# A change to a kernel

A Trainium2 kernel in raw Bass. Each change is traced through the code before it is run; then its result is given, and at the end why.

## The inputs

The reference program's inputs, by name, type and shape:

~~~text
x: float32 [4, 512, 512]
fside_BxS2xS2_0: float32 [4, 512, 512]
ctx_1024: float32 [4, 512, 256]
L0_attn_q_weight: float32 [512, 512]
L0_attn_k_weight: float32 [512, 512]
L0_attn_v_weight: float32 [512, 512]
L0_attn_o_weight: float32 [512, 512]
L0_attn_q_bias: float32 [512]
L0_attn_k_bias: float32 [512]
L0_attn_v_bias: float32 [512]
L0_attn_o_bias: float32 [512]
L0_ffn_router_w: float32 [8, 512]
L0_ffn_w1: float32 [2048, 512]
L0_ffn_b1: float32 [2048]
L0_ffn_w2: float32 [512, 2048]
L0_ffn_b2: float32 [512]
~~~

## The kernel

This version passes the check below. Parts that the changes do not touch are left out, as marked.

~~~python
from contextlib import ExitStack
import concourse.bass as bass
from concourse import mybir
F32, BF16, F16, U32 = mybir.dt.float32, mybir.dt.bfloat16, mybir.dt.float16, mybir.dt.uint32
ALU, ACT, AX = mybir.AluOpType, mybir.ActivationFunctionType, mybir.AxisListType
RMAX = bass.bass_isa.ReduceOp.max
P = 128
B, S, D = 4, 512, 512
T = B * S
NT = T // P
CT = D // P
HEADS, DH = 32, 16
CHUNK = 64
NC = T // CHUNK
GH = 4
NG = HEADS // GH
NI = B * NG
KB = S // P
QMAX = 7.0
ROUND = 12582912.0
TWO_ONES = 1.0 + 0x3F80 / 2.0 ** 23
LN_EPS = 1e-5
W_TOP, H_TOP = 2.0 ** 14, 2.0 ** 15
X_NORM = 23.0
HALVES = ((0, 0), (0, 1), (1, 0))
E, CAP, FF = 8, 128, 2048
SLOTS = E * CAP
ST = SLOTS // P
FT = FF // P
FFH = D // 2
EPS = 1e-6
Q8 = 127.0
RING = 4
MROW = 96
Q_PARTS = (0, 0, 0, 1, 1, 2)
K_PARTS = (0, 1, 2, 0, 1, 0)
class Own:
    def __init__(self, eng, sem):
        self.eng, self.sem, self.n = eng, sem, 0
    def __call__(self, ins):
        self.n += 1
        ins.then_inc(self.sem, 1)
        self.eng.wait_ge(self.sem, self.n)
def decoder_kernel(nc, x, fside, ctxw, wq, wk, wv, wo, bq, bk, bv, bo, router, w1, b1, w2, b2, out):
    ctx = ExitStack()
    with ctx:
        def sb(name, shape, dt=F32):
            return ctx.enter_context(nc.sbuf_tensor(name, shape, dt))
        def sem(name):
            return ctx.enter_context(nc.semaphore(name))
        def dram(name, shape, dt=F32):
            return nc.dram_tensor(name, shape, dt, kind="Internal").ap()
        slab = [sb(f"slab{i}", [P, 8192]) for i in range(5)]
        X = slab[0][:, :].rearrange("p (t d) -> p t d", d=D)
        HT = slab[1][:, :].rearrange("p (b c t) -> p b c t", b=B, c=CT)
        QT = slab[2][:, 0:4096].bitcast(BF16).rearrange("p (b c t) -> p b c t", b=B, c=CT)
        QTF = slab[2][:, 0:4096].bitcast(BF16)
        XF = [slab[2][:, 4096:6144], slab[2][:, 6144:8192], slab[1][:, 6144:8192]]
        SPLIT = slab[1][:, 0:6144].bitcast(BF16).rearrange("p (r s t) -> p r s t", r=2, s=3)
        WT3 = slab[3][:, 0:6144].rearrange("p (m i o) -> p m i o", m=3, i=CT)
        WR = slab[4][:, 0:4096].rearrange("p (r o d) -> p r o d", r=2, o=CT)
        WI = slab[4][:, 4096:6144].bitcast(BF16).rearrange("p (r o d) -> p r o d", r=2, o=CT)
        WTMP = slab[4][:, 6144:8192].rearrange("p (o d) -> p o d", o=CT)
        V = slab[4][:, :].rearrange("p (b g k c) -> p b g k c", b=B, g=NG, k=KB)
        CBB = slab[3][:, :].rearrange("p (t d) -> p t d", d=D)
        QP = slab[2][:, 0:4096].bitcast(BF16).rearrange("p (r h q) -> p r h q", r=RING, h=GH)
        KP = slab[2][:, 4096:8192].bitcast(BF16).rearrange("p (r h q) -> p r h q", r=RING, h=GH)
        PROB = slab[3][:, :].rearrange("p (k h q) -> p k h q", k=KB, h=GH)
        CTX = slab[1][:, :].rearrange("p (g q) -> p g q", q=S)
        H2 = slab[1][:, :].rearrange("p (t d) -> p t d", d=D)
        DIN = (D, FFH)
        def tiles(n, lo, width, dt=F32):
            a = slab[n][:, lo:lo + (width * 4 if dt == F32 else width * 2)]
            a = a if dt == F32 else a.bitcast(dt)
            return a.rearrange("p (t d) -> p t d", t=4)
        def turned(n, lo, w):
            return slab[n][:, lo:lo + w * 2].bitcast(BF16).rearrange("p (i t) -> p i t", i=w // P)
        LSTEPS = 2 * B
        def chain(n):
            return n % 2
        def layer(n):
            return (n // 2) % 2
        def batch(n):
            return 2 * (n % 2) + n // 4
        def width(n):
            return DIN[layer(n)]
        OWN_SLAB = (2, 4)
        LW = [[tiles(3, 4096 * c + 2048 * a, DIN[a]) for a in range(2)] for c in range(2)]
        LA = [tiles(3, 4096 * c + 3072, FFH) for c in range(2)]
        LXQ = [[tiles(m, 0, w, BF16) for w in DIN] for m in OWN_SLAB]
        LWQ = [[tiles(m, 1024, w, BF16) for w in DIN] for m in OWN_SLAB]
        LXT = [[turned(m, 2048, w) for w in DIN] for m in OWN_SLAB]
        LWT = [[turned(m, 3072, w) for w in DIN] for m in OWN_SLAB]
        LXM, LWM = [slab[m][:, 2048:2560] for m in OWN_SLAB], [slab[m][:, 2560:3072] for m in OWN_SLAB]
        LH = [tiles(m, 4096, D) for m in OWN_SLAB]
        DIAG = [slab[m][:, 6144:7680].rearrange("p (a d) -> p a d", a=3) for m in OWN_SLAB]
        ROWW = [slab[m][:, 7680:8192] for m in OWN_SLAB]
        def xin(n):
            return H2[:, 4 * batch(n):4 * batch(n) + 4] if layer(n) == 0 else LA[chain(n)]
        WRAW1 = slab[2][:, :].rearrange("p (j d) -> p j d", d=D)
        WRAW2 = slab[1][:, :].rearrange("p (o f) -> p o f", o=CT)
        def halves(ap, n):
            return ap.bitcast(F16).rearrange("p (s n f) -> p s n f", s=2, n=n)
        W1T, W2T = halves(slab[3][:, :], CT), halves(slab[4][:, :], FT)
        XG = slab[2][:, 0:4096].rearrange("p (t d) -> p t d", d=D)
        XGT = halves(slab[2][:, 4096:8192], CT)
        HID = [halves(slab[n][:, :], FT) for n in range(2)]
        SPREAD = slab[4][:, 0:DH * P]
        DENS, RECIP = slab[4][:, 2048:2560], slab[4][:, 2560:3072]
        EARLY = NI - RING
        ROWS_A = (B - 1) * NG * GH
        WB = sb("WB", [P, 4, CT, D], BF16)
        WOT = sb("WOT", [P, CT, D])
        HB = sb("HB", [P, 4, D])
        SWV, SWO = sb("SWV", [P, D]), sb("SWO", [P, D])
        identf, ones = sb("identf", [P, P]), sb("ones", [P, P])
        identb = sb("identb", [P, P], BF16)
        CXS = HB[:, 0:2]
        VST = HB[:, 2:4].rearrange("p r (k h c) -> p r k h c", k=KB, h=GH)
        stats = sb("stats", [P, NT, 6])
        mv = sb("mv", [P, NT, 2])
        ve, rstd, half = sb("ve", [P, NT]), sb("rstd", [P, NT]), sb("half", [P, NT])
        sw, swi, wamax = sb("sw", [P, 4, CT]), sb("swi", [P, 4, CT]), sb("wamax", [P, CT])
        bcol = sb("bcol", [P, 2, CT])
        cbrow = sb("cbrow", [NC, D])
        small = {n: sb(n, [P, CT * NC]) for n in ("mx", "mn", "cbias", "cmax", "ind", "pw", "inv", "pws", "sc")}
        tm, tmaxb, s0, s0i = sb("tm", [P, NC]), sb("tmaxb", [P, NC]), sb("s0", [P, NC]), sb("s0i", [P, NC])
        s0col = sb("s0col", [P, NT])
        AQ, BQ = sb("AQ", [P, 2, CT, NC]), sb("BQ", [P, 2, CT, NC])
        NM = SWV[:, 144:144 + 16 * RING].rearrange("p (r n) -> p r n", r=RING)
        MS = SWV[:, 128:144].bitcast(BF16).rearrange("p (a s c) -> p a s c", a=2, s=2)
        MT = SWV[0:16, 0:128].bitcast(BF16).rearrange("p (a q) -> p a q", a=2)
        rnd = sb("rnd", [P, 2])
# ... lines 134 to 140 left out
        def route(*shape, dt=F32):
            n = 1
            for d in shape:
                n *= d
            words = n if dt != BF16 else n // 2
            a = wbf[:, at[0]:at[0] + words]
            at[0] += words
            if dt != F32:
                a = a.bitcast(dt)
            names = "abcd"[:len(shape)]
            return a.rearrange(f"p ({' '.join(names)}) -> p {' '.join(names)}",
                               **{k: v for k, v in zip(names[1:], shape[1:])}) if len(shape) > 1 else a
        tri, onesb = route(P, dt=BF16), route(P, dt=BF16)
        RWT = route(CT, 32)
        LG, PR = route(NT, E), route(NT, E)
        mxl = route(NT)
        TOP, IDX = route(NT, E), route(NT, E, dt=U32)
        idxf = route(2, NT)
        iota8 = route(E, dt=F32)
        OH = route(2 * NT, E)
        OHB = route(2 * NT, E, dt=BF16)
        CUMA, CUMB, TOT = route(2 * NT, E), route(2 * NT, E), route(2 * NT, E)
# ... lines 163 to 167 left out
        META = route(NT, 4)
        SMETA = route(ST, 4)
        sid = route(ST, dt=U32)
        RWRAW = route(D)
        LGT = route(S)
# ... lines 173 to 180 left out
        WBANK = (0, 1, 6, 7)
        b2row = WOT[:, 0]
        YR = WOT[:, 1:3]
        PS = ctx.enter_context(nc.psum_tensor("PS", [P, 8, 512], F32))
        WTRB = PS[:, 4:6, :].rearrange("p a b -> p (a b)").bitcast(BF16).rearrange("p (i o) -> p i o", i=CT)
        QKS = [dram(f"{n}_split", [3, NI, GH * DH, S], BF16) for n in "qk"]
        CVD = [dram(f"chunk_bias_rows{n}", [NC, D]) for n in range(2)]
        METAD = dram("slot_tokens", [SLOTS, 4])
        CBT = small["mn"][:, :].rearrange("p (c n) -> p c n", c=CT)
        DEN = dram("denominators", [NI * GH, S])
        BCN = B * CT * (S // CHUNK)
        def bc(ap):
            return ap.unsqueeze(2).broadcast_to([P, ap.shape[1], CHUNK])
        def by_chain(ap):
            return ap.rearrange("p (a b t) -> p a b t", a=2, b=2)
        def by_chunk(ap):
            return ap.rearrange("p (n k) -> p n k", k=CHUNK)
        def over_channels(ap):
            return ap[:, :].rearrange("p (b c n) -> p c b n", b=B, c=CT)
        Q_DVE, Q_ACT = 73, 22
        def quantised(lo, hi):
            a = slab[1][:, CHUNK * lo:CHUNK * hi]
            return a, by_chunk(a)
# ... lines 204 to 222 left out
        qk_in = [sem(f"qk_in{r}") for r in range(RING)]
        s_ready, s_free, ms_ready, mt_ready, mt_copied = (
            sem(n) for n in ("s_ready", "s_free", "ms_ready", "mt_ready", "mt_copied"))
        mrow_in = [sem("mrow_in0"), sem("mrow_in1")]
        st_ready, probs, vst_ready, pv_done, cx_copied = (
            sem(n) for n in ("st_ready", "probs", "vst_ready", "pv_done", "cx_copied"))
        cx_out = [sem("cx_out0"), sem("cx_out1")]
        den_in = [sem("den_in0"), sem("den_in1")]
        rd_ready, rb_mm = sem("rd_ready"), sem("rb_mm")
        norm_done = sem("norm_done")
        bo_in, o_mm, o_scaled, o_added, x1_done = (sem(n) for n in ("bo_in", "o_mm", "o_scaled", "o_added", "x1_done"))
        lw_in = [sem(f"lw_in{n}") for n in range(4)]
        l_max, l_maxt, l_ratio, l_root, l_diag, l_row, l_xs, l_scale, l_scaled, l_xq, l_wq, l_qt, l_rowt, l_out = (
            sem("l_" + n) for n in ("max", "maxt", "ratio", "root", "diag", "row", "xs", "scale", "scaled", "xq", "wq", "qt",
                                    "rowt", "out"))
        l_mm, l_h, l_silu, l_diagw = sem("l_mm"), sem("l_h"), sem("l_silu"), sem("l_diagw")
        x2_done, x2_out, w1_in, w2_in, b12_in, rw_in, meta_init = (
            sem(n) for n in ("x2_done", "x2_out", "w1_in", "w2_in", "b12_in", "rw_in", "meta_init"))
        lgt_ready, logit_tr, wt_tr, wt_out, rwt_ready, logit_mm, lg_ready, lg_exp = (
            sem(n) for n in ("lgt_ready", "logit_tr", "wt_tr", "wt_out", "rwt_ready", "logit_mm", "lg_ready", "lg_exp"))
        oh_ready, cum_ready, any_ready, rank_ready, dest_ready, meta_out, meta_in = (
            sem(n) for n in ("oh_ready", "cum_ready", "any_ready", "rank_ready", "dest_ready", "meta_out", "meta_in"))
        sid_ready, xg_zero = sem("sid_ready"), sem("xg_zero")
        xg_in = [sem(f"xg_in{t}") for t in range(ST)]
        sq_ready, b1_ready, f_top, f_scales, wt_lo, x_lo, gelu_done, hid_lo = (
            sem(n) for n in ("sq_ready", "b1_ready", "f_top", "f_scales", "wt_lo", "x_lo", "gelu_done", "hid_lo"))
        f1_mm, gelu_out, f2_mm, y_ready, y_out = (sem(n) for n in ("f1_mm", "gelu_out", "f2_mm", "y_ready", "y_out"))
        def steps(eng, body):
            for i in range(RING):
                body(i, i)
            with eng.Fori(1, NI // RING - 1) as n:
                for r in range(RING):
                    body(n * RING + r, r)
            for i in range(NI - RING, NI):
                body(i, i % RING)
        ORDER = [(0, 0), (1, 0), (0, 1), (1, 1), (2, 0), (2, 1), (3, 0), (3, 1)]
        DONE = {k: ORDER.index((k, 1)) for k in range(KB)}
        LEAD = [[("S", 1 + (2 * s + 4 + e) // 16, (2 * s + 4 + e) % 16) for e in range(2)]
                + [("M", 1, s // 4)] * (s % 4 == 3) for s in range(8)]
        TURN = [item for part in LEAD for item in part]
        SBANK = (0, 1, 7)
        NORM_BANKS = 3 * SBANK + (2, 3, 4, 5) + SBANK
        SPREADS = {1: 1, 2: 1, 3: 1, 5: 1, 6: 1, 7: 1}
        MTP = PS[0:16, SBANK[2], 0:64].bitcast(BF16)
        assert all(n % 3 == 2 for n, item in enumerate(TURN) if item[0] == "M") and len(TURN) % 3 == 0
        def norm_banks(k):
            return 4 if k < 3 else 2
        def v_bank(t):
            return 4 * (1 - t // 2 % 2) + t % 2
        def exists(j):
            return not isinstance(j, int) or 0 <= j < NI
        def turns(i, lo=0, hi=len(TURN)):
            for n in range(lo, hi):
                kind, ahead, m = TURN[n]
                if exists(i + ahead):
                    yield kind, i + ahead, m, n
        def wait(eng, semaphore, value):
            if not isinstance(value, int) or value > 0:
                eng.wait_ge(semaphore, value)
        block = ctx.enter_context(nc.Block())
        @block.sync
        def _(sp):
            weights = (wq, wk, wv, wo)
            def load_w(m):
                if m >= 2:
                    sp.dma_start(WR[:, m % 2], weights[m].rearrange("(o p) d -> p o d", p=P)).then_inc(w_in[m], 16)
                    return
                for g in range(2):
                    for h in range(GH):
                        sp.dma_start(WR[64 * g + h:64 * g + 64:GH, m % 2],
                                     weights[m].rearrange("(o g h j) d -> g h j o d", g=2, h=GH, j=DH)[g, h]
                                     ).then_inc(w_in[m], 16)
            def load_x(b):
                sp.dma_start(X[:, 4 * b:4 * b + 4], x[b].rearrange("(t p) d -> p t d", p=P)).then_inc(x_in[b], 16)
# ... lines 297 to 314 left out
            def load_qk(i, r):
                row = 0
                for count in (3, 2, 1):
                    for m, dst in enumerate((QP, KP)):
                        part = Q_PARTS[row // DH]
                        src = QKS[m][part:part + 1] if m == 0 else QKS[m][0:count]
                        src = src[:, bass.ds(i, 1)].rearrange("s a (j h) q -> (s a) j (h q)", h=GH)
                        if m == 0:
                            src = src.broadcast_to([count, DH, GH * S])
                        sp.dma_start(dst[row:row + DH * count, r].rearrange("p h q -> p (h q)"),
                                     src).then_inc(qk_in[r], 16)
                    row += DH * count
# ... lines 327 to 364 left out
            for n in range(LSTEPS):
                if n >= 4:
                    sp.wait_ge(l_wq, n - 3)
                src = (fside, ctxw)[layer(n)][batch(n)]
                sp.dma_start(LW[chain(n)][layer(n)], src.rearrange("(o p) d -> p o d", p=P)).then_inc(lw_in[n % 4], 16)
            sp.dma_start(RWRAW[0:E], router).then_inc(rw_in, 16)
            sp.dma_start(b1col[:, :], b1.rearrange("(j p) -> p j", p=P), allow_slow_non_contiguous=True).then_inc(b12_in, 16)
            sp.dma_start(b2row, b2.unsqueeze(0).broadcast_to([P, D])).then_inc(b12_in, 16)
            sp.wait_ge(x2_done, 3)
# ... lines 374 to 385 left out
        def _(pool):
# ... lines 387 to 394 left out
            def inv_std(lo, hi, k):
                pool.wait_ge(ve_ready, k)
                r, v, h = (by_chain(a[:, :])[:, :, lo:hi] for a in (rstd, ve, half))
                nc.gpsimd.tensor_tensor(r, v, h, ALU.pow).then_inc(rstd_ready, 1)
# ... lines 399 to 412 left out
            for k, v in enumerate((bq, bk)):
                for g in range(2):
                    for h in range(GH):
                        pool.dma_start(bcol[64 * g + h:64 * g + 64:GH, k],
                                       v.rearrange("(o g h j) -> g h j o", g=2, h=GH, j=DH)[g, h],
                                       allow_slow_non_contiguous=True).then_inc(bcol_in, 16)
            quantise(1)
            def third(k):
                pool.wait_ge(qk_m, k + 1)
                nc.gpsimd.tensor_tensor(SPLIT[:, k % 2, 2], XF[k % 3], SPLIT[:, k % 2, 1],
                                        ALU.subtract).then_inc(qk_l, 1)
# ... lines 424 to 433 left out
            def body(i, r):
                wait(pool, pv_done, KB * (i - 1))
                src = slab[4][:, bass.ds(i * (KB * 64), KB * 64)].rearrange("p (k h j) -> p k h j", k=KB, h=GH)
                for k in range(KB):
                    ins = nc.gpsimd.tensor_copy(VST[:, r % 2, k, :, 0:DH], src[:, k])
                ins.then_inc(vst_ready, 1)
                if isinstance(i, int) and i in (EARLY, EARLY + 1):
                    n = 64 * (i - EARLY)
                    nc.gpsimd.tensor_copy(SPREAD.rearrange("p (r j) -> p r j", j=DH)[:, n:n + 64],
                                          identf[:, n:n + 64].unsqueeze(2).broadcast_to([P, 64, DH])).then_inc(consts, 1)
# ... lines 444 to 446 left out
            for t in range(NT):
                pool.wait_ge(o_scaled, t + 1)
                nc.gpsimd.tensor_tensor(HB[:, t % 4], HB[:, t % 4], CBB[:, t], ALU.add).then_inc(o_added, 1)
            inv_std(0, 1, 2)
            own(nc.gpsimd.memset(ls[:, :], 0.5))
            def root(n):
                w = width(n) // P
                pool.wait_ge(l_ratio, n + 1)
                nc.gpsimd.tensor_tensor(lsi[:, 0:w], lr[:, 0:w], ls[:, 0:w], ALU.pow).then_inc(l_root, 1)
            def weight_diagonal(n):
                c = chain(n)
                pool.wait_ge(l_scale, n + 1)
                nc.gpsimd.tensor_tensor(DIAG[c][:, 2].rearrange("p (o q) -> p o q", q=P),
                                        identf[:, :].unsqueeze(1).broadcast_to([P, CT, P]),
                                        lsc[c][:, 1].unsqueeze(2).broadcast_to([P, CT, P]), ALU.mult).then_inc(l_diagw, 1)
            for n in range(LSTEPS):
                root(n)
# ... lines 464 to 480 left out
            def largest(k, lo, hi):
                own(nc.gpsimd.partition_all_reduce(ftop[:, lo:hi], fsum[:, lo:hi], P, RMAX))
                own(nc.gpsimd.tensor_scalar(froot[:, k:k + 1], ftop[:, lo:lo + 1], 1e-30, None, ALU.max))
                nc.gpsimd.tensor_tensor(froot[:, k:k + 1], froot[:, k:k + 1], half[:, 0:1], ALU.pow).then_inc(f_top, 1)
# ... lines 485 to 509 left out
        def _(dve):
# ... lines 511 to 513 left out
            def weight(m):
                dve.wait_ge(w_in[m], 16 if m >= 2 else 128)
                own(nc.vector.tensor_reduce(wamax[:, :], WR[:, m % 2], AX.X, ALU.max, apply_absolute_value=True))
                own(nc.vector.tensor_scalar(sw[:, m], wamax[:, :], 1.0 / QMAX, 1e-9, ALU.mult, ALU.max))
                nc.vector.reciprocal(swi[:, m], sw[:, m]).then_inc(sw_ready, 1)
            def statistics(lo, hi):
                for t in range(lo, hi):
                    ins = nc.vector.bn_stats(stats[:, t], X[:, t])
                own(ins)
            def moments(lo, hi):
                for t in range(NT):
                    if lo <= t // KB % 2 < hi:
                        ins = nc.vector.bn_aggr(mv[:, t], stats[:, t])
                own(ins)
                nc.vector.tensor_scalar(by_chain(ve[:, :])[:, :, lo:hi], by_chain(mv[:, :, 1])[:, :, lo:hi], LN_EPS, None,
                                        ALU.add).then_inc(ve_ready, 1)
            def norm(k):
                if k == 1:
                    for b in range(B):
                        dve.wait_ge(x_in[b], 16)
                        statistics(KB * b, KB * b + KB)
                    moments(0, 2)
                dve.wait_ge(rstd_ready, (1, 5)[k - 1])
                for t in range(NT):
                    if t >= 4:
                        dve.wait_ge(rows_tr, NT * (k - 1) + t - 3)
                    nc.vector.tensor_scalar(HB[:, t % 4], X[:, t], mv[:, t, 0:1], rstd[:, t:t + 1],
                                            ALU.subtract, ALU.mult).then_inc(rows_ready, 1)
            def extremes(b):
                lo, hi = b * BCN // B, (b + 1) * BCN // B
                _, v = quantised(lo, hi)
                nc.vector.tensor_reduce(small["mx"][:, lo:hi], v, AX.X, ALU.max)
                own(nc.vector.tensor_reduce(small["mn"][:, lo:hi], v, AX.X, ALU.min))
            def quantise(k):
# ... lines 548 to 554 left out
                nc.vector.tensor_reduce(tm[:, :].rearrange("p (b n) -> p b n", b=B),
                                        s["cmax"][:, :].rearrange("p (b c n) -> p b n c", b=B, c=CT), AX.X,
                                        ALU.max).then_inc(tm_ready, 1)
                nc.vector.tensor_copy(flat["mn"].rearrange("p (c b n) -> p c b n", b=B, c=CT),
                                      over_channels(s["cbias"])).then_inc(cbt_ready, 1)
                own(nc.vector.memset(flat["pw"], 2.0 ** -7))
                dve.wait_ge(tmax_ready, k)
                def each_tile(ap):
                    return ap[:, :].rearrange("p (b n) -> p b n", b=B).unsqueeze(2).broadcast_to([P, B, CT, NC // B])
                def four(ap):
                    return ap[:, :].rearrange("p (b c n) -> p b c n", b=B, c=CT)
# ... lines 566 to 624 left out
            def rest(k):
                dve.wait_ge(qk_h, k + 1)
                nc.vector.tensor_tensor(XF[k % 3], XF[k % 3], SPLIT[:, k % 2, 0], ALU.subtract).then_inc(qk_r, 1)
            def v_rows(t):
                dve.wait_ge(v_mm, t + 1)
                if t >= 4:
                    dve.wait_ge(v_added, t - 3)
                nc.vector.scalar_tensor_tensor(HB[:, t % 4], PS[:, v_bank(t)], s0col[:, t:t + 1], SWV[:, :],
                                               ALU.mult, ALU.mult).then_inc(v_scaled, 1)
# ... lines 634 to 652 left out
            def maxima(i, r, lo=0):
                for kind, j, m, n in turns(i, lo):
# ... lines 655 to 658 left out
                    nc.vector.tensor_reduce(NM[:, ring, m:m + 1], PS[:, SBANK[n % 3], :], AX.X, ALU.max,
                                            negate=True).then_inc(s_free, 1)
                    if m % 8 == 7:
                        pair = m // 8
# ... lines 663 to 684 left out
            def residual(t):
                dve.wait_ge(o_added, t + 1)
                nc.vector.tensor_tensor(X[:, t], X[:, t], HB[:, t % 4], ALU.add).then_inc(x1_done, 1)
            for t in range(NT):
                dve.wait_ge(o_mm, t + 1)
                if t >= 4:
                    dve.wait_ge(x1_done, t - 3)
                nc.vector.scalar_tensor_tensor(HB[:, t % 4], PS[:, t % 4], s0col[:, t:t + 1], SWO[:, :],
                                               ALU.mult, ALU.mult).then_inc(o_scaled, 1)
                if t >= 2:
                    residual(t - 2)
            residual(NT - 2)
            residual(NT - 1)
            dve.wait_ge(x1_done, NT)
            for b in (0, 2):
                statistics(KB * b, KB * b + KB)
            moments(0, 1)
            def second_norm(n):
                dve.wait_ge(rstd_ready, 2 + n // 4)
                for t in range(4 * batch(n), 4 * batch(n) + 4):
                    ins = nc.vector.tensor_scalar(H2[:, t], X[:, t], mv[:, t, 0:1], rstd[:, t:t + 1], ALU.subtract,
                                                  ALU.mult)
                own(ins)
            def meanwhile(n):
                if n < 2:
                    b = 2 * n + 1
                    statistics(KB * b, KB * b + KB)
                if n == 0:
                    second_norm(1)
                if n == 1:
                    moments(1, 2)
                if n in (2, 3):
                    second_norm(n + 2)
                if n in (4, 5):
                    finish(n - 2)
                if n == 5:
                    moments(0, 1)
            def scales(n):
                c, w, xi, wi = chain(n), width(n), xin(n), LW[chain(n)][layer(n)]
                ic = w // P
                dve.wait_ge(lw_in[n % 4], 16 * (n // 4 + 1))
                nc.vector.tensor_reduce(LWM[c][:, 0:w], wi.rearrange("p t d -> p d t"), AX.X, ALU.max,
                                        apply_absolute_value=True)
                nc.vector.tensor_reduce(LXM[c][:, 0:w], xi.rearrange("p t d -> p d t"), AX.X, ALU.max,
                                        apply_absolute_value=True).then_inc(l_max, 1)
                dve.wait_ge(l_maxt, n + 1)
                own(nc.vector.tensor_reduce(lmax[:, :, 0:ic], PS[:, 4 * c:4 * c + 2, 0:w].rearrange(
                    "p a (i q) -> p a i q", q=P), AX.X, ALU.max))
                own(nc.vector.tensor_scalar(lmax[:, :, 0:ic], lmax[:, :, 0:ic], EPS, None, ALU.max))
                own(nc.vector.reciprocal(lr[:, 0:ic], lmax[:, 1, 0:ic]))
                nc.vector.tensor_tensor(lr[:, 0:ic], lr[:, 0:ic], lmax[:, 0, 0:ic], ALU.mult).then_inc(l_ratio, 1)
                dve.wait_ge(l_ratio, n + 1)
                dve.wait_ge(l_root, n + 1)
                own(nc.vector.tensor_scalar(roots[:, 1, 0:ic], lsi[:, 0:ic], EPS, None, ALU.max))
                own(nc.vector.reciprocal(roots[:, 0, 0:ic], roots[:, 1, 0:ic]))
                nc.vector.tensor_tensor(DIAG[c][:, 0:2, 0:w].rearrange("p a (i q) -> p a i q", q=P),
                                        identf[:, :].unsqueeze(1).unsqueeze(1).broadcast_to([P, 2, ic, P]),
                                        roots[:, :, 0:ic].unsqueeze(3).broadcast_to([P, 2, ic, P]),
                                        ALU.mult).then_inc(l_diag, 1)
                meanwhile(n)
                dve.wait_ge(l_row, 2 * n + 2)
                nc.vector.tensor_tensor(xi, xi, PS[:, 4 * c + 2:4 * c + 3, 0:w].broadcast_to([P, 4, w]), ALU.mult)
                nc.vector.tensor_tensor(wi, wi, PS[:, 4 * c + 3:4 * c + 4, 0:w].broadcast_to([P, 4, w]),
                                        ALU.mult).then_inc(l_xs, 1)
            def steps_of_rounding(n):
                c, xi, wi = chain(n), xin(n), LW[chain(n)][layer(n)]
                dve.wait_ge(l_xs, n + 1)
                nc.vector.tensor_reduce(lmax[:, 0], xi, AX.X, ALU.max, apply_absolute_value=True)
                own(nc.vector.tensor_reduce(lmax[:, 1], wi, AX.X, ALU.max, apply_absolute_value=True))
                own(nc.vector.tensor_scalar(lsc[c], lmax, EPS, 1.0 / Q8, ALU.max, ALU.mult))
                nc.vector.reciprocal(lin[c], lsc[c]).then_inc(l_scale, 1)
                dve.wait_ge(l_scale, n + 1)
                for t in range(4):
                    ins = nc.vector.tensor_scalar(xi[:, t], xi[:, t], lin[c][:, 0, t:t + 1], ROUND, ALU.mult, ALU.add)
                own(ins)
                nc.vector.tensor_scalar(LXQ[c][layer(n)], xi, ROUND, None, ALU.subtract).then_inc(l_xq, 1)
            def product(n):
                c = chain(n)
                dve.wait_ge(l_out, 3 * n + 3)
                for t in range(4):
                    dve.wait_ge(l_mm, 4 * n + t + 1)
                    nc.vector.scalar_tensor_tensor(LH[c][:, t], PS[:, 4 * c + (2, 3, 0, 1)[t]], lsc[c][:, 0, t:t + 1],
                                                   ROWW[c], ALU.mult, ALU.mult).then_inc(l_h, 1)
            def finish(n):
                c = chain(n)
                if layer(n) == 0:
                    dve.wait_ge(l_silu, 2 * (n // 4) + c + 1)
                    own(nc.vector.tensor_tensor(LA[c], LH[c][:, :, 0:FFH], LH[c][:, :, FFH:D], ALU.mult))
                else:
                    b = batch(n)
                    dve.wait_ge(l_h, 4 * n + 4)
                    nc.vector.tensor_tensor(X[:, 4 * b:4 * b + 4], X[:, 4 * b:4 * b + 4], LH[c], ALU.add
                                            ).then_inc(x2_done, 1)
                    dve.wait_ge(x2_done, 2 * (n // 4) + c + 1)
                    statistics(4 * b, 4 * b + 4)
            second_norm(0)
            for n in range(LSTEPS):
                scales(n)
                steps_of_rounding(n)
                if n:
                    product(n - 1)
                    if n - 1 not in (2, 3):
                        finish(n - 1)
            product(LSTEPS - 1)
            finish(LSTEPS - 1)
            moments(1, 2)
            norm(2)
            dve.wait_ge(b12_in, 32)
            nc.vector.tensor_reduce(fsum[:, 1:2], b1col[:, :], AX.X, ALU.max, apply_absolute_value=True).then_inc(b1_ready, 1)
            own(nc.vector.memset(RWT, 0.0))
            dve.wait_ge(rwt_ready, 1)
            nc.vector.tensor_copy(RWT[:, :, 0:E], PS[:, 0, 0:CT * E].rearrange("p (c e) -> p c e", e=E)).then_inc(rwt_ready, 1)
# ... lines 797 to 799 left out
            own(nc.vector.tensor_copy(LG.rearrange("p (b q) e -> p b q e", b=B),
                                      PS[:, 0].rearrange("p (q b e) -> p b q e", b=B, e=32)[:, :, :, 0:E]))
            own(nc.vector.tensor_reduce(mxl, LG, AX.X, ALU.max))
            nc.vector.tensor_tensor(LG, LG, mxl.unsqueeze(2).broadcast_to([P, NT, E]), ALU.subtract).then_inc(lg_ready, 1)
            dve.wait_ge(lg_exp, 1)
            own(nc.vector.tensor_reduce(mxl, PR, AX.X, ALU.add))
            own(nc.vector.reciprocal(wgt, mxl))
            own(nc.vector.tensor_tensor(PR, PR, wgt.unsqueeze(2).broadcast_to([P, NT, E]), ALU.mult))
            for t in range(NT):
                ins = nc.vector.max(TOP[:, t], PR[:, t])
            own(ins)
            for t in range(NT):
# ... lines 812 to 819 left out
            def prefix(total, a, b, count):
                src, step = total, 1
                while step < count:
                    dst = a if src is not a else b
                    own(nc.vector.tensor_copy(dst[:, 0:step], src[:, 0:step]))
                    own(nc.vector.tensor_tensor(dst[:, step:count], src[:, step:count], src[:, 0:count - step], ALU.add))
                    src, step = dst, 2 * step
                return src
# ... lines 828 to 856 left out
            def low(n):
                part = W1T[:, :, :, P * n:P * n + P] if n < FT else W2T[:, :, n - FT]
                ps = PS[:, WBANK[n % 4]]
                ps = ps.rearrange("p (c q) -> p c q", c=CT) if n < FT else ps
                dve.wait_ge(wt_out, n + 1)
                nc.vector.scalar_tensor_tensor(part[:, 1], ps, fw[:, n // FT:n // FT + 1], part[:, 0], ALU.mult,
                                               ALU.subtract).then_inc(wt_lo, 1)
# ... lines 864 to 876 left out
            def low_rows(t):
                dve.wait_ge(rows_out, 2 * NT + t + 1)
                nc.vector.tensor_tensor(XGT[:, 1, :, P * t:P * t + P], PS[:, 6 + t % 2].rearrange("p (c q) -> p c q", c=CT),
                                        XGT[:, 0, :, P * t:P * t + P], ALU.subtract).then_inc(x_lo, 1)
# ... lines 881 to 899 left out
        def _(pe):
            pe.wait_ge(consts, 2)
            pe.wait_ge(dve_own, 1)
            def weight(m):
                pe.wait_ge(wi_ready, m + 1)
                pe.wait_ge(wb_out, m)
                for o in range(CT):
                    for i in range(CT):
                        ins = nc.tensor.transpose(WTRB[:, i, P * o:P * o + P], WI[:, m % 2, o, P * i:P * i + P], identb[:, :])
                ins.then_inc(wb_tr, 1)
                pe.wait_ge(wo_out, m)
                for o in range(CT):
                    for i in range(CT):
                        ins = nc.tensor.transpose(PS[:, i, P * o:P * o + P], WR[:, m % 2, o, P * i:P * i + P], identf[:, :])
                ins.then_inc(wo_tr, 1)
            def norm(k, count=NT, first=0):
                for t in range(first, count):
                    n = NT * (k - 1) + t
                    pe.wait_ge(rows_ready, n + 1)
                    banks = norm_banks(k)
                    if t >= banks:
                        pe.wait_ge(rows_out, n - banks + 1)
                        if k == 3:
                            pe.wait_ge(x_lo, t - 1)
                    for c in range(CT):
                        ins = nc.tensor.transpose(PS[:, 8 - banks + t % banks, P * c:P * c + P], HB[:, t % 4, P * c:P * c + P], identf[:, :])
                    ins.then_inc(rows_tr, 1)
# ... lines 927 to 936 left out
            for n in range(2):
                nc.tensor.matmul(PS[:, 3 + n, :], ones[:, :], HB[:, 2 * n], start=True, stop=True).then_inc(swrow_ready, 1)
            pe.wait_ge(cbt_ready, 1)
            for m in range(2):
# ... lines 941 to 970 left out
            def ahead(i, r, lo, hi):
                for kind, j, m, n in turns(i, lo, hi):
# ... lines 973 to 989 left out
                    nc.tensor.matmul(PS[:, SBANK[n % 3], :], QP[0:MROW, ring, h, P * t:P * t + P], KP[0:MROW, ring, h, :],
                                     start=True, stop=True).then_inc(s_ready, 1)
            def context(i, r, k):
                pe.wait_ge(probs, 8 * i + DONE[k] + 1)
                if k == 0:
                    pe.wait_ge(vst_ready, i + 1)
                    wait(pe, cx_copied, i)
                for h in range(GH):
                    ins = nc.tensor.matmul(PS[32 * h:32 * h + 32, 6, :], VST[:, r % 2, k, h, :], PROB[:, k, h, :],
                                           start=k == 0, stop=k == KB - 1)
                ins.then_inc(pv_done, 1)
# ... lines 1001 to 1024 left out
            def spread(lo, hi):
                for n in range(lo, hi):
                    early = n < ROWS_A * DH // P
                    if n == 0 or n == ROWS_A * DH // P:
                        pe.wait_ge(consts, 5)
                        pe.wait_ge(rd_ready, 1 if early else 2)
                    if n == 9:
                        pe.wait_ge(probs, 8 * NI)
                    if 3 <= n < 9:
                        pe.wait_ge(norm_done, n - 2)
                    if n >= 13:
                        pe.wait_ge(norm_done, n - 6)
                    rows = ROWS_A if early else P
                    nc.tensor.matmul(PS[:, NORM_BANKS[n]], SPREAD[0:rows, P * n:P * n + P], RECIP[0:rows],
                                     start=True, stop=True).then_inc(rb_mm, 1)
            ahead(-2, -2, 13, 18)
            ahead(-1, -1, 0, 18)
# ... lines 1042 to 1049 left out
                ins = nc.tensor.matmul(PS[0:NC, 7, :], CBT[:, i], WOT[:, i], start=i == 0, stop=i == CT - 1)
            ins.then_inc(cb_ready, 1)
            pe.wait_ge(q_dve, 6)
            pe.wait_ge(q_act, 2)
            pe.wait_ge(q_pool, 2)
            for t in range(NT):
                if t >= 4:
                    pe.wait_ge(o_scaled, t - 3)
                for i in range(CT):
                    ins = nc.tensor.matmul(PS[:, t % 4, :], QT[:, t // 4, i, P * (t % 4):P * (t % 4) + P], WB[:, 3, i], start=i == 0,
                                           stop=i == CT - 1)
                ins.then_inc(o_mm, 1)
            pe.wait_ge(o_scaled, NT)
            def turn_maxima(n):
                c = chain(n)
                pe.wait_ge(l_max, n + 1)
                if n < 2:
                    pe.wait_ge(cbrow_ready, 2)
                for a, m in enumerate((LXM[c], LWM[c])):
                    for i in range(width(n) // P):
                        ins = nc.tensor.transpose(PS[:, 4 * c + a, P * i:P * i + P], m[:, P * i:P * i + P], identf[:, :])
                ins.then_inc(l_maxt, 1)
            def spread_roots(n):
                c, w = chain(n), width(n)
                pe.wait_ge(l_diag, n + 1)
                for a in range(2):
                    nc.tensor.matmul(PS[:, 4 * c + 2 + a, 0:w], ones[:, :], DIAG[c][:, a, 0:w], start=True,
                                     stop=True).then_inc(l_row, 1)
            def turn(n, k):
                c = chain(n)
                ps = PS[:, 4 * c + 2 * (1 - k):4 * c + 2 * (1 - k) + 2].rearrange("p a b -> p (a b)").bitcast(BF16)
                pe.wait_ge((l_xq, l_wq)[k], n + 1)
                if k:
                    pe.wait_ge(l_out, 3 * n + 1)
                for i in range(width(n) // P):
                    for t in range(4):
                        ins = nc.tensor.transpose(ps[:, S * i + P * t:S * i + P * t + P],
                                                  (LXQ, LWQ)[k][c][layer(n)][:, t, P * i:P * i + P], identb[:, :])
                ins.then_inc(l_qt, 1)
            turn_maxima(0)
            spread_roots(0)
            for n in range(LSTEPS):
                c, ic, more = chain(n), width(n) // P, n + 1 < LSTEPS
                pe.wait_ge(l_diagw, n + 1)
                nc.tensor.matmul(PS[:, 4 * c, :], ones[:, :], DIAG[c][:, 2], start=True, stop=True).then_inc(l_rowt, 1)
                if more:
                    turn_maxima(n + 1)
# ... lines 1097 to 1101 left out
                for t in range(4):
                    for i in range(ic):
                        ins = nc.tensor.matmul(PS[:, 4 * c + (2, 3, 0, 1)[t]], LXT[c][layer(n)][:, i, P * t:P * t + P],
                                               LWT[c][layer(n)][:, i], start=i == 0, stop=i == ic - 1)
                    ins.then_inc(l_mm, 1)
            pe.wait_ge(l_h, 8 * B)
            norm(2)
            pe.wait_ge(rw_in, 16)
# ... lines 1110 to 1124 left out
            for a, m in enumerate((tri, onesb)):
                nc.tensor.matmul(PS[:, 2 + a, 0:2 * NT * E], m[:, :], OHB.rearrange("p t e -> p (t e)"), start=True,
                                 stop=True).then_inc(cum_ready, 1)
            pe.wait_ge(any_ready, 1)
            for a, m in enumerate((tri, onesb)):
                nc.tensor.matmul(PS[:, 4 + a, 0:NT], m[:, :], anyb, start=True, stop=True).then_inc(rank_ready, 1)
            for n in range(2 * FT):
                if n % FT == 0:
# ... lines 1133 to 1166 left out
        def _(act):
            def weight(m):
                act.wait_ge(wb_tr, m + 1)
                nc.scalar.activation(WB[:, m], WTRB, ACT.Copy).then_inc(wb_out, 1)
                act.wait_ge(wo_tr, m + 1)
                nc.scalar.activation(WT3[:, m] if m < 3 else WOT[:, :, :], PS[:, 0:4, :], ACT.Copy).then_inc(wo_out, 1)
            def norm(k, dst=HT, count=NT):
                for t in range(count):
                    n = NT * (k - 1) + t
                    act.wait_ge(rows_tr, n + 1)
                    nc.scalar.activation(HT[:, t // 4, :, P * (t % 4):P * (t % 4) + P] if dst is HT
                                         else dst[:, 0, :, P * t:P * t + P], PS[:, 8 - norm_banks(k) + t % norm_banks(k)].rearrange(
                                             "p (c q) -> p c q", c=CT), ACT.Copy).then_inc(rows_out, 1)
            def round_weight(m):
                act.wait_ge(sw_ready, m + 1)
                if m:
                    act.wait_ge(wi_ready, m)
                for o in range(CT):
                    nc.scalar.activation(WTMP[:, o], WR[:, m % 2, o], ACT.Identity, bias=rnd[:, 0:1],
                                         scale=swi[:, m, o:o + 1]).then_inc(w_scaled, 1)
                act.wait_ge(w_scaled, CT * (m + 1))
                if m >= 2:
                    act.wait_ge(wb_tr, m - 1)
                nc.scalar.activation(WI[:, m % 2], WTMP[:, :, :], ACT.Identity, bias=rnd[:, 1:2]).then_inc(wi_ready, 1)
            def quantise(k):
# ... lines 1192 to 1194 left out
                for bias, scale in ((small["ind"], None), (None, small["inv"])):
                    for q in range(lo, hi):
                        part, _ = quantised(q, q + 1)
                        nc.scalar.activation(part, part, ACT.Identity, bias=bias[:, q:q + 1] if bias else rnd[:, 0:1],
                                             scale=scale[:, q:q + 1] if scale else 1.0).then_inc(q_step, 1)
                    count_q[0] += hi - lo
                    act.wait_ge(q_step, count_q[0])
# ... lines 1202 to 1221 left out
            def second(k):
                act.wait_ge(qk_r, k + 1)
                nc.scalar.activation(SPLIT[:, k % 2, 1], XF[k % 3], ACT.Copy).then_inc(qk_m, 1)
# ... lines 1225 to 1235 left out
            def copy_maxima(j, r, pair):
                act.wait_ge(mt_ready, 2 * j + pair + 1)
                wait(act, mrow_in[pair], 16 * j)
                nc.scalar.activation(MT[:, pair], MTP, ACT.Copy).then_inc(mt_copied, 1)
                act.wait_ge(mt_copied, 2 * j + pair + 1)
                act.dma_start(QP[MROW:MROW + 2, r % RING, 2 * pair:2 * pair + 2].rearrange("a h (t q) -> a (h t) q", q=P),
                              MT[:, pair]).then_inc(mrow_in[pair], 16)
            def copy_context(i, r):
                act.wait_ge(pv_done, KB * i + KB)
                wait(act, cx_out[r % 2], 40 * (i - r % 2))
                nc.scalar.activation(CXS[:, r % 2], PS[:, 6, :], ACT.Copy).then_inc(cx_copied, 1)
            def body(i, r):
                for s, (k, pair) in enumerate(ORDER):
                    act.wait_ge(st_ready, 8 * i + s + 1)
                    if pair == 0:
                        wait(act, pv_done, KB * (i - 1) + k + 1)
                    nc.scalar.activation(PROB[:, k, 2 * pair:2 * pair + 2], PS[:, 2 + 2 * (s % 2):4 + 2 * (s % 2), :],
                                         ACT.Exp).then_inc(probs, 1)
                    if s == 2 and not (isinstance(i, int) and i == 0):
                        copy_context(i - 1, (r - 1) % RING)
                    if s in (4, 7) and exists(i + 1):
                        copy_maxima(i + 1, r + 1, s // 7)
# ... lines 1258 to 1262 left out
            def silu(n):
                act.wait_ge(l_h, 4 * n + 4)
                gate = LH[chain(n)][:, :, 0:FFH]
                nc.scalar.activation(gate, gate, ACT.Silu).then_inc(l_silu, 1)
            for n in range(LSTEPS):
                c, a = chain(n), layer(n)
# ... lines 1269 to 1272 left out
                act.wait_ge(l_scaled, 4 * n + 4)
                nc.scalar.activation(LWQ[c][a], LW[c][a], ACT.Identity, bias=rnd[:, 1:2]).then_inc(l_wq, 1)
                if n and layer(n - 1) == 0:
                    silu(n - 1)
# ... lines 1277 to 1283 left out
            norm(2)
            act.wait_ge(l_h, 8 * B)
            act.wait_ge(x2_done, B)
            act.wait_ge(w1_in, 16)
# ... lines 1288 to 1306 left out
            for n in range(2 * FT):
# ... lines 1308 to 1313 left out
                act.wait_ge(gelu_done, n + 1)
                nc.scalar.activation(HID[h][:, 0, j], HB[:, n % 4], ACT.Copy, scale=fhid).then_inc(gelu_out, 1)
_INS = ["x", "fside_BxS2xS2_0", "ctx_1024", "L0_attn_q_weight", "L0_attn_k_weight", "L0_attn_v_weight",
        "L0_attn_o_weight", "L0_attn_q_bias", "L0_attn_k_bias", "L0_attn_v_bias", "L0_attn_o_bias",
        "L0_ffn_router_w", "L0_ffn_w1", "L0_ffn_b1", "L0_ffn_w2", "L0_ffn_b2"]
def kernel(**inputs):
# ... lines 1320 to 1325 left out
    for name in _INS:
        a = _np.ascontiguousarray(inputs[name])
        arrays[f"in_{name}"] = a
        args.append(nc.dram_tensor(f"in_{name}", a.shape, _mybir.dt.from_np(a.dtype), kind="ExternalInput").ap())
    args.append(nc.dram_tensor("out_dram", (4, 512, 512), _mybir.dt.float32, kind="ExternalOutput").ap())
# ... lines 1331 to 1334 left out
~~~

## The check

Each version is built for the chip and then run in the instruction-level simulator with its race detector on. The run must end, and the outputs must be finite and agree with the reference within bounds. A version can fail by a data race, a semaphore race, a deadlock, NaN or inf, wrong values, a read of memory that it has not written, or a refusal by the build. The simulator fills memory that was never written with NaN and refuses most reads of bytes that still belong to an earlier tile.

## Change 1, to the kernel above

~~~diff
--- before.py
+++ after.py
@@ -91,7 +91,7 @@
         LWQ = [[tiles(m, 1024, w, BF16) for w in DIN] for m in OWN_SLAB]
         LXT = [[turned(m, 2048, w) for w in DIN] for m in OWN_SLAB]
         LWT = [[turned(m, 3072, w) for w in DIN] for m in OWN_SLAB]
-        LXM, LWM = [slab[m][:, 2048:2560] for m in OWN_SLAB], [slab[m][:, 2560:3072] for m in OWN_SLAB]
+        LXM = [slab[m][:, 2048:2560] for m in OWN_SLAB]
         LH = [tiles(m, 4096, D) for m in OWN_SLAB]
         DIAG = [slab[m][:, 6144:7680].rearrange("p (a d) -> p a d", a=3) for m in OWN_SLAB]
         ROWW = [slab[m][:, 7680:8192] for m in OWN_SLAB]
@@ -115,6 +115,7 @@
         SWV, SWO = sb("SWV", [P, D]), sb("SWO", [P, D])
         identf, ones = sb("identf", [P, P]), sb("ones", [P, P])
         identb = sb("identb", [P, P], BF16)
+        LWM = [HB[:, 0], HB[:, 1]]
         CXS = HB[:, 0:2]
         VST = HB[:, 2:4].rearrange("p r (k h c) -> p r k h c", k=KB, h=GH)
         stats = sb("stats", [P, NT, 6])
@@ -235,7 +236,7 @@
         l_max, l_maxt, l_ratio, l_root, l_diag, l_row, l_xs, l_scale, l_scaled, l_xq, l_wq, l_qt, l_rowt, l_out = (
             sem("l_" + n) for n in ("max", "maxt", "ratio", "root", "diag", "row", "xs", "scale", "scaled", "xq", "wq", "qt",
                                     "rowt", "out"))
-        l_mm, l_h, l_silu, l_diagw = sem("l_mm"), sem("l_h"), sem("l_silu"), sem("l_diagw")
+        l_wmax, l_mm, l_h, l_silu, l_diagw = sem("l_wmax"), sem("l_mm"), sem("l_h"), sem("l_silu"), sem("l_diagw")
         x2_done, x2_out, w1_in, w2_in, b12_in, rw_in, meta_init = (
             sem(n) for n in ("x2_done", "x2_out", "w1_in", "w2_in", "b12_in", "rw_in", "meta_init"))
         lgt_ready, logit_tr, wt_tr, wt_out, rwt_ready, logit_mm, lg_ready, lg_exp = (
@@ -705,7 +706,14 @@
                     ins = nc.vector.tensor_scalar(H2[:, t], X[:, t], mv[:, t, 0:1], rstd[:, t:t + 1], ALU.subtract,
                                                   ALU.mult)
                 own(ins)
+            def weight_maxima(n):
+                dve.wait_ge(lw_in[n % 4], 16 * (n // 4 + 1))
+                nc.vector.tensor_reduce(LWM[chain(n)][:, 0:width(n)],
+                                        LW[chain(n)][layer(n)].rearrange("p t d -> p d t"), AX.X, ALU.max,
+                                        apply_absolute_value=True).then_inc(l_wmax, 1)
             def meanwhile(n):
+                if n + 1 < LSTEPS:
+                    weight_maxima(n + 1)
                 if n < 2:
                     b = 2 * n + 1
                     statistics(KB * b, KB * b + KB)
@@ -722,9 +730,6 @@
             def scales(n):
                 c, w, xi, wi = chain(n), width(n), xin(n), LW[chain(n)][layer(n)]
                 ic = w // P
-                dve.wait_ge(lw_in[n % 4], 16 * (n // 4 + 1))
-                nc.vector.tensor_reduce(LWM[c][:, 0:w], wi.rearrange("p t d -> p d t"), AX.X, ALU.max,
-                                        apply_absolute_value=True)
                 nc.vector.tensor_reduce(LXM[c][:, 0:w], xi.rearrange("p t d -> p d t"), AX.X, ALU.max,
                                         apply_absolute_value=True).then_inc(l_max, 1)
                 dve.wait_ge(l_maxt, n + 1)
@@ -778,6 +783,7 @@
                     dve.wait_ge(x2_done, 2 * (n // 4) + c + 1)
                     statistics(4 * b, 4 * b + 4)
             second_norm(0)
+            weight_maxima(0)
             for n in range(LSTEPS):
                 scales(n)
                 steps_of_rounding(n)
@@ -1062,10 +1068,10 @@
             pe.wait_ge(o_scaled, NT)
             def turn_maxima(n):
                 c = chain(n)
-                pe.wait_ge(l_max, n + 1)
                 if n < 2:
                     pe.wait_ge(cbrow_ready, 2)
-                for a, m in enumerate((LXM[c], LWM[c])):
+                for a, m, ready in ((1, LWM[c], l_wmax), (0, LXM[c], l_max)):
+                    pe.wait_ge(ready, n + 1)
                     for i in range(width(n) // P):
                         ins = nc.tensor.transpose(PS[:, 4 * c + a, P * i:P * i + P], m[:, P * i:P * i + P], identf[:, :])
                 ins.then_inc(l_maxt, 1)
~~~

### Trace

1. The hunks, in order.
 - `LWM` loses its place at slab words 2560:3072; `LXM` keeps 2048:2560.
 - `LWM = [HB[:, 0], HB[:, 1]]`: one [128, 512] F32 row per chain, in `HB`.
 - New semaphore `l_wmax`.
 - New DVE function `weight_maxima(n)`: waits `lw_in`, reduces `LW` into `LWM`, increments `l_wmax`. `meanwhile(n)` calls it for n + 1 when n + 1 < 8.
 - `scales(n)` loses the `lw_in` wait and the weight reduction.
 - `weight_maxima(0)` follows `second_norm(0)`.
 - PE `turn_maxima(n)` now turns `LWM` first into bank 4c+1 behind `l_wmax`, then `LXM` into bank 4c behind `l_max`. `l_maxt` rides on the last transpose.

2. New home in `HB`: is any earlier user still live? The last users are `o_scaled` writes, Pool's `o_added` in-place add, and DVE `residual`, which reads `HB[:, t % 4]`. `residual(NT - 1)` waits `o_added` 16, and DVE then executes `dve.wait_ge(x1_done, NT)`. That precedes `second_norm(0)` and `weight_maxima(0)`, so the old rows are finished with. `CXS` aliases the same rows, but the `o_scaled` writes already come after it. The next user is `norm(2)` on DVE, writing `HB[:, 0]` after step 7. By then DVE has passed `l_maxt` 8 in `scales(7)`, so PE has finished reading `LWM`. SBUF space does not grow.

3. Reuse of `LWM` between steps: `weight_maxima(2)` runs in `meanwhile(1)` and writes `HB[:, 0]`, read before by `turn_maxima(0)`. DVE passed `l_maxt` 1 in `scales(0)`. For n = 7, `meanwhile(6)` writes `HB[:, 1]`, last read by `turn_maxima(5)`; `l_maxt` 6 was passed in `scales(5)`. Since `l_maxt` is on the last PE transpose, and the Trainium skill's TensorE page states that matmuls complete in program order, the earlier `LWM` transposes are covered.

4. Weight loads and deadlock: `weight_maxima(4)` in `meanwhile(3)` waits `lw_in[0]` at 32. That load waits `l_wq` 1, given by ACT in step 0. `weight_maxima(7)` in `meanwhile(6)` waits `lw_in[3]` at 32, and its load waits `l_wq` 4, given in step 3. Neither depends on later DVE work. `LW` for n + 1 belongs to the other chain from step n, so the in-place multiply by bank 4c+3 in `scales(n)` does not touch it. The multiply in `scales(n + 1)` is by the same engine that waited `lw_in`. The wait removed from `scales` is therefore replaced.

5. The moved signal: what did `l_max` n + 1 guarantee for PE besides data in `LXM` and `LWM`? The DVE loop is `scales(n)`, `steps_of_rounding(n)`, `product(n - 1)`, perhaps `finish(n - 1)`, then `scales(n + 1)`. The `l_max` increment of step n + 1 came in `scales(n + 1)`, after `product(n - 1)`. Chain(n + 1) equals chain(n − 1), so the old wait also told PE that the product banks of the same chain had been read. Now `l_wmax` for n + 1 is incremented in `meanwhile(n)`, inside `scales(n)`, which is before `product(n - 1)`.

6. Which banks? For n = 1 take `turn_maxima(2)`, with c = 0. Its first loop entry is `(1, LWM[c], l_wmax)`, so four transposes write `PS[:, 1, 0:512]`. (Layer of step 2 is 1, so width is 256: two transposes, columns 0:256.) `product(0)` reads `PS[:, 4 * c + (2, 3, 0, 1)[t]]`: t = 3 reads bank 1, all 512 columns. The same bank and columns 0:256 therefore hold the result of step 0's matmuls. The count "four" above is wrong; two is right.

7. Does any other PE wait hold `turn_maxima(2)` back? In PE iteration 0 the matmuls of step 0 end with `l_mm` 1 to 4. Iteration 1 opens with `pe.wait_ge(l_diagw, n + 1)`, value 2, then a matmul to bank 4, then `turn_maxima(2)` with `l_wmax` at 3.
 - `l_diagw` 2 comes from Pool after `l_scale` 2, which DVE gives in `steps_of_rounding(1)`, before `product(0)`.
 - `l_wmax` 3 is given still earlier, in `meanwhile(1)`.
 - Left-out PE lines of iteration 0 precede the step 0 matmuls; a wait there for `l_h` 4 would be unsatisfiable, as `product(0)` waits `l_mm` 4. Those of iteration 1 follow `turn_maxima(2)`.
 
 A Pool wait on `l_h` in the left-out part of its loop could in principle delay `l_diagw`, but the printed `weight_diagonal` waits only `l_scale`.

8. What does DVE still have to do after `l_scale` 2? Four `tensor_scalar` ops on `xi`, an `own` wait, the write of `LXQ`, then `product(0)` with `dve.wait_ge(l_out, 3)` and four products, bank 1 being the last. PE needs only Pool's diagonal and one matmul. So PE can write bank 1 well ahead of the t = 3 read. The Trainium skill's PSUM page says that a TensorE write and a VectorE access of one bank and quadrant at once collide, and the engines are ordered only by semaphores. Neither `l_wmax` nor `l_diagw` orders this write after the read.

9. Does it recur? At n = 2, `turn_maxima(3)` writes bank 5 while `product(1)` reads bank 5 at t = 3; likewise on each step to n = 6. Bank 4c is safe, as `LXM` still waits `l_max`. The first two turns are safe: `turn_maxima(0)` follows `pe.wait_ge(o_scaled, NT)`, and `turn_maxima(1)` has no product before it in bank 5.

10. Operands: a DVE reduction SBUF to SBUF in F32 and a PE transpose of F32 with `identf` keep their former kinds, so no refusal is seen. `l_wmax` is incremented only by DVE's compute reductions, in order, and only rises, which leaves no semaphore race.

11. Weighing: the one fault is the unordered pair on bank 1, PE transpose of `LWM` for step 2 against DVE's t = 3 read in `product(0)`. Wrong values would follow too if the run went on, since the transpose overwrites the product, but the race detector should meet the unordered pair first. The forecast is a data race on PSUM.

Verdict before the run: it fails with a data race (chance of passing: 4 in 100).

### Result

The version failed with a data race.

~~~text
PsumBankConflict: PSUM bank conflict (core 0): DVE READ(PS) and the earlier PE WRITE(PS) both use PSUM bank 1, partitions 0-31, and nothing orders them: the earlier instruction is PE instruction #2178 and engine DVE is only synchronized with PE instructions through #2175.
Prior Instruction I-5136 :  PE Matmult out=[dt.float32@PS_set+640:[[4096, 128], [1, 128]]] in=[dt.float32@identf_set:[[128, 128], [1, 128]], dt.float32@HB_set+128:[[2048, 128], [1, 128]]] start_tensor_calc=True stop_tensor_calc=True is_transpose=True tile_size=(128, 128) tile_position=(0, 0) 
Current Instruction I-2369 : DVE TensorScalarPtr wait:S[l_mm]>=4 out=[dt.float32@slab2_set+5632:[[8192, 128], [1, 512]]] in=[dt.float32@PS_set+512:[[4096, 128], [1, 512]], dt.float32@sc_set+3:[[128, 128], [1, 1]], dt.float32@slab2_set+7680:[[8192, 128], [1, 512]]] op0=AluOpType.mult reverse0=False op1=AluOpType.mult reverse1=False apply_transpose=False is_tensor_scalar_addr=False is_scalar_tensor_tensor=True is_tensor_tensor_scan=False negate_second_output=False  update:S[l_h]++1
~~~

## Trying a fix

Steps 5 to 8 found this fault: the PE transpose reads `HB_set+128` for `turn_maxima(2)`, and the DVE read is t = 3 of `product(0)`, bank 1. The repair has to order each weight turn after that chain's previous product; `l_h` at 4n - 4 counts it.

~~~diff
--- before.py
+++ after.py
@@ -1071,4 +1071,6 @@
                 if n < 2:
                     pe.wait_ge(cbrow_ready, 2)
+                if n >= 2:
+                    pe.wait_ge(l_h, 4 * n - 4)
                 for a, m, ready in ((1, LWM[c], l_wmax), (0, LXM[c], l_max)):
                     pe.wait_ge(ready, n + 1)
~~~

`product(n - 2)` ends with `l_h` at 4n - 4, so bank 4c+1 is read before the turn for every n from 2 to 7. No cycle is added: the old `l_max` wait lay after that same product in DVE order. The weight turn still precedes the wait for `l_max`. What remains is a hazard in left-out lines, such as another use of `HB`, which the first fault may have hidden; that looks unlikely. Chance of passing: 93 in 100.

The patched version passed the check.

The pass confirms that the wait orders the weight turn after the product read, and shows no second fault; the patched version was not run on a chip. The patch cures the fault and adds no more order than needed, since 4n - 4 is the count of the t = 3 read itself. It gives up the turn's overlap with that product. Turning `LXM` first, behind `l_max`, would also order it, but would give up the early weight turn.

## Why change 1 failed

The rule is that of the Trainium skill's PSUM page: a TensorE write and a VectorE read of one bank and quadrant need a semaphore between them. Before the change `l_max`, given in `scales(n)` after `product(n - 2)`, supplied it. A chip could be harmed too (not run): overlap raises `PSUM_COLLISION`, and a transpose landing before the read replaces columns 0:256 of the product.

The trace in hindsight. Steps 5 to 8 decided it and hold: they found what else the old `l_max` wait had ordered, then the bank and the pair. Step 6 miscounted four transposes and corrected itself to two; width 256 gives two. Step 7 left open that left-out Pool lines could delay `l_diagw`; the result settles that nothing there orders the pair. The later pairs of step 9, on banks 5 and 1 up to n = 6, were not reached by the failing run; the repair's wait covers them, and the patched version passed.

To carry over. When a wait is replaced by an earlier signal from the same engine, list what else that engine finished before the old increment, and check all that is read or written behind the new wait, PSUM by bank and quadrant, against the accesses that the old wait had ordered.
